# A change to a kernel

A Trainium2 kernel in Tile for eight cores. Each change is traced through the code before it is run; then its result is given, and at the end why.

## The inputs

From the reference program:

~~~python
kernel_name = 'mk_decoder_preln_d1_seqx_r4_e0db53'
~~~

The reference program's inputs, by name, type and shape, before any split over the cores:

~~~text
x: bfloat16 [64, 128, 512]
ctx_2048: bfloat16 [64, 128, 512]
L0_attn_in_proj_w: bfloat16 [2048, 512]
L0_attn_conv_w: bfloat16 [1024, 1, 4]
L0_attn_conv_b: bfloat16 [1024]
L0_attn_x_proj_w: bfloat16 [160, 1024]
L0_attn_dt_proj_w: bfloat16 [1024, 128]
L0_attn_dt_proj_b: bfloat16 [1024]
L0_attn_A_log: bfloat16 [1024, 16]
L0_attn_D: bfloat16 [1024]
L0_attn_out_proj_w: bfloat16 [512, 1024]
L0_xattn_w_in: bfloat16 [384, 128]
L0_xattn_b_in: bfloat16 [384]
L0_xattn_w_out: bfloat16 [128, 128]
L0_xattn_b_out: bfloat16 [128]
L0_xattn_w_ct: bfloat16 [128, 128]
L0_xattn_b_ct: bfloat16 [128]
L0_ffn_router_w: bfloat16 [8, 512]
L0_ffn_down_w: bfloat16 [8, 16, 512]
L0_ffn_up_w: bfloat16 [8, 512, 16]
~~~

## The kernel

This version passes the check below. Parts that the changes do not touch are left out, as marked.

~~~python
import concourse.bass as bass
from concourse import mybir
from concourse.masks import make_identity
F32 = mybir.dt.float32
BF = mybir.dt.bfloat16
AF = mybir.ActivationFunctionType
ALU = mybir.AluOpType
AX = mybir.AxisListType
PSUM = bass.MemoryType.PSUM
L = 128
H = 512
NI = 8
NS = 16
EPS = 1e-5
GROUPS = [1, 2, 2, 2, 1]
BIG = 1e28
NEG = -1e30
def input_shard_spec():
    ax = ("core_a", "core_b", "hbm")
    return {"x": (ax, None, None), "ctx_2048": (ax, None, None)}
class K:
# ... lines 22 to 28 stand in the diff
        if self.tail and self.rot % 5 < 3:
            return self.dbp.tile(shape, dt, tag="dbx", name="pt")
        return self.mp.tile(shape, dt, tag="mp", name="pm")
    def transposes(self, dst, blocks, copies):
        nc = self.nc
        for i in range(0, len(blocks), 8):
            ps = self.pp(dt=BF)
            grp = blocks[i : i + 8]
            for k, blk in enumerate(grp):
# ... lines 38 to 43 stand in the diff
        self.nc.sync.dma_start(out=x[:], in_=self.ins["x"][self.b0[g] : self.b0[g] + nb].rearrange("b l h -> l b h"))
        return x
    def setup(self, S0):
        nc, ins, C, F, P = self.nc, self.ins, self.cp, self.fp, self.big
        self.ident = C.tile([128, 128], BF, name="ident")
        make_identity(nc, self.ident[:])
        S0["x"] = self.load_x(0)
# ... lines 51 to 60 stand in the diff
            ps = self.pp()
            nc.tensor.matmul(ps[:], wz[:, 0:128], wz[:], start=True, stop=True)
        cw = C.tile([128, NI, 4], BF, name="cw")
        nc.sync.dma_start(out=cw[:], in_=ins["L0_attn_conv_w"].rearrange("(t p) o k -> p t (o k)", p=128))
        pv = C.tile([128, 3, NI], BF, name="pv")
        for j, nm in enumerate(["L0_attn_conv_b", "L0_attn_dt_proj_b", "L0_attn_D"]):
            nc.sync.dma_start(out=pv[:, j, :], in_=ins[nm].rearrange("(t p) -> p t", p=128))
# ... lines 68 to 78 stand in the diff
        self.phalf = C.tile([128, 4], F32, name="phalf")
        nc.gpsimd.memset(self.phalf[:], -0.5)
        self.up = [F.tile([128, 4, 132], BF, name=f"up{i}") for i in range(2)]
        for t in self.up:
            nc.gpsimd.memset(t[:, :, 0:4], 0.0)
        self.cb, self.xpn, self.dwn, self.alog, self.cw = pv, xpn, dwn, alog, cw
    def setup1(self):
        nc, C, F = self.nc, self.cp, self.fp
        self.convd = F.tile([128, NI, 4, 128], BF, name="convd")
        for e, a, b in ((nc.vector, 0, 3), (nc.gpsimd, 3, NI)):
            sh = [128, b - a, 4, 128]
            e.tensor_tensor(self.convd[:, a:b], self.ident[:, None, None, :].broadcast_to(sh),
                            self.cw[:, a:b, :, None].broadcast_to(sh), ALU.mult)
        self.A = C.tile([128, NI, NS], F32, name="A")
        nc.scalar.activation(self.A[:], self.alog[:], AF.Exp)
        self.pvf = C.tile([128, 3, NI], F32, name="pvf")
        nc.vector.tensor_copy(self.pvf[:], self.cb[:])
        nc.vector.tensor_scalar(self.A[:], self.A[:], -1.0, None, ALU.mult)
        dh = C.tile([128, NI], BF, name="dh")
        nc.vector.tensor_scalar(dh[:], self.cb[:, 2, :], 0.5, None, ALU.mult)
        self.dh = dh
        self.Dd = C.tile([128, NI, 128], BF, name="Dd")
    def setup_D(self):
        nc = self.nc
        sh = [128, NI, 128]
        nc.gpsimd.tensor_tensor(self.Dd[:], self.ident[:, None, :].broadcast_to(sh), self.dh[:, :, None].broadcast_to(sh), ALU.mult)
    def w_in(self, c, hb):
        nc = self.nc
        self.transposes(
            self.wiT[:, hb, c * 1024 : (c + 1) * 1024],
            [self.wnat[c][:, t, hb * 128 : hb * 128 + 128] for t in range(8)],
            nc.vector.tensor_copy if hb % 2 == 0 else nc.scalar.copy,
        )
    def w_x(self):
        nc = self.nc
        for half in range(2):
            ps = self.pp(dt=BF)
            w = 128 if half == 0 else 32
            for t in range(8):
                nc.tensor.transpose(ps[:, t * 128 : t * 128 + w], self.xpn[:w, half, t * 128 : t * 128 + 128], self.ident[:w, :w])
            nc.vector.tensor_scalar(
                self.xpT[:, :, half * 128 : half * 128 + w],
# ... lines 121 to 137 stand in the diff
        nc.sync.dma_start(out=wn[:, 3, :], in_=ins["L0_xattn_w_out"][:, :])
        wc = C.tile([128, 128], BF, name="wc")
        nc.sync.dma_start(out=wc[:], in_=ins["L0_xattn_w_ct"][:, :])
        bi = C.tile([128, 6], BF, name="bi")
        nc.sync.dma_start(out=bi[:, 0:3], in_=ins["L0_xattn_b_in"].rearrange("(t p) -> p t", p=128))
        nc.sync.dma_start(out=bi[:, 3:4], in_=ins["L0_xattn_b_out"].rearrange("(t p) -> p t", p=128))
        nc.sync.dma_start(out=bi[:, 4:5], in_=ins["L0_xattn_b_ct"].rearrange("(t p) -> p t", p=128))
        fn = P.tile([128, 3, 512], BF, tag="diagb", name="fn", bufs=4)
        dn, un, rn = fn[:, 0, :], fn[:, 1, :].rearrange("p (h e i) -> p h e i", h=4, e=8), fn[:, 2, :]
        nc.sync.dma_start(out=dn, in_=ins["L0_ffn_down_w"].rearrange("e i h -> (e i) h"))
        for hb in range(4):
            nc.sync.dma_start(out=un[:, hb], in_=ins["L0_ffn_up_w"][:, hb * 128 : hb * 128 + 128, :].rearrange("e p i -> p e i"))
        nc.sync.dma_start(out=rn[:8, :], in_=ins["L0_ffn_router_w"][:, :])
        self.maskB = C.tile([128, 2, 256], BF, name="maskB")
        nc.gpsimd.memset(self.maskB[:], 0.0)
        for s in range(2):
            m = self.maskB[:, s, :]
            nc.gpsimd.affine_select(out=m, in_=m, compare_op=ALU.is_ge, fill=NEG, base=0, pattern=[[1, 256]], channel_multiplier=-1)
            nc.gpsimd.affine_select(out=m, in_=m, compare_op=ALU.is_ge, fill=NEG, base=128, pattern=[[-1, 256]], channel_multiplier=1)
# ... lines 157 to 162 stand in the diff
            nc.gpsimd.memset(t[:, 192:320], 0.0)
# ... lines 164 to 175 stand in the diff
                yield 800
# ... lines 177 to 194 stand in the diff
        nc.vector.tensor_copy(self.bias[:, 4:5], bi[:, 4:5])
        yield 800
        self.dnT = C.tile([128, 4 * 128], BF, name="dnT")
        self.transposes(self.dnT[:], [dn[:, hb * 128 : hb * 128 + 128] for hb in range(4)], nc.vector.tensor_copy)
        self.upT = C.tile([128, 512], BF, name="upT")
        self.transposes(self.upT[:], [un[:, hb].rearrange("p e i -> p (e i)") for hb in range(4)], half)
        yield 800
        self.rT = C.tile([128, 4, 8], BF, name="rT")
        ps = self.pp(dt=BF)
        for hb in range(4):
            nc.tensor.transpose(ps[:, hb * 8 : hb * 8 + 8], rn[:8, hb * 128 : hb * 128 + 128], self.ident[:8, :8])
        nc.vector.tensor_copy(self.rT.rearrange("p a b -> p (a b)"), ps[:, 0:32])
        yield 800
    def ln_stats(self, src):
        nc, S, n = self.nc, self.small, len(src)
# ... lines 210 to 215 left out
        nc.gpsimd.tensor_scalar(rs[:], mv[:, :, 1], EPS, 1.0, ALU.add, ALU.mult)
        nc.gpsimd.tensor_tensor(rs[:], rs[:], self.phalf[:, :n], ALU.pow)
        return mv, rs
    def ln_apply(self, src, dst, st):
        for i in range(len(src)):
            self.nc.vector.tensor_scalar(dst[i], src[i], st[0][:, i, 0:1], st[1][:, i : i + 1], ALU.subtract, ALU.mult)
    def F1(self, g, S):
        nc, F, nb = self.nc, self.fp, GROUPS[g]
# ... lines 224 to 232 left out
        for j in range(nb):
            ps = self.pp(dt=BF)
            for hb in range(4):
# ... lines 236 to 240 left out
        ps = self.pp()
# ... lines 242 to 251 left out
    def F2(self, g, S):
        nc, W, nb = self.nc, self.work, GROUPS[g]
        n, kt = nb * 128, 4 // nb
        for it in range(0, NI + kt, kt):
# ... lines 256 to 261 left out
            if it:
# ... lines 263 to 269 left out
                u = W.tile([128, kt, n], BF, tag="u", name="u", bufs=8)
                self.silu2(u.rearrange("p k n -> p (k n)"), ps2)
                S["u"] += [u[:, k, :] for k in range(kt)]
            pup = up
            yield 2560
    def F3(self, g, S):
        n = GROUPS[g] * 128
        kt = 512 // n
        for it in range(0, NI, kt):
            ps = self.inproj(g, 8 + it, S)
            gs = self.work.tile([128, kt, n], BF, tag="gs", name="gs", bufs=8)
            self.silu2(gs.rearrange("p k n -> p (k n)"), ps)
            S["gs"] += [gs[:, k, :] for k in range(kt)]
            yield 2048
    def F4(self, g, S):
        nc, W, nb = self.nc, self.work, GROUPS[g]
        n = nb * 128
        u = S["u"]
        ps = self.pp()
        for b in range(nb):
            for it in range(NI):
                nc.tensor.matmul(ps[:, b * 32 : b * 32 + 32], u[it][:, b * 128 : b * 128 + 128], self.xpT[:, it, 128:160],
                                 start=it == 0, stop=it == 7)
        bt = W.tile([128, nb, 16], BF, tag="bt", name="bt", bufs=2)
        ctk = W.tile([128, nb, 16], BF, tag="ctk", name="ctk", bufs=2)
        pv = ps[:, 0 : nb * 32].rearrange("p (b t n) -> p b t n", b=nb, t=2)
        nc.vector.tensor_copy(ctk[:], pv[:, :, 1, :])
        nc.vector.tensor_scalar(bt[:], pv[:, :, 0, :], 0.5, None, ALU.mult)
        S["bt"], S["B"] = bt, []
        yield 1200
        ps = self.pp()
        for it in range(NI):
            nc.tensor.matmul(ps[:, :n], self.xpT[:, it, 0:128], u[it], start=it == 0, stop=it == 7)
        pc = self.pp(dt=BF)
        for b in range(nb):
            nc.tensor.transpose(pc[:16, b * 128 : b * 128 + 128], ctk[:, b, :], self.ident[:])
        ts = self.fp.tile([128, n], BF, tag="ts", name="ts", bufs=1)
        nc.vector.tensor_copy(ts[:], ps[:, :n])
        S["ts"] = ts
        ct = self.fp.tile([128, n], BF, tag="ct", name="ct", bufs=1)
# ... lines 310 to 316 stand in the diff
    def diag(self, g, j, S):
        nc = self.nc
        d = self.big.tile([128, NS, 128], BF, tag="diagb", name="diagb", bufs=4)
        nc.gpsimd.tensor_tensor(d[:], self.ident[:, None, :].broadcast_to([128, NS, 128]),
                                S["bt"][:, j, :, None].broadcast_to([128, NS, 128]), ALU.mult)
        S["B"].append(d)
    def F5a(self, g, S):
        nc, W, nb = self.nc, self.work, GROUPS[g]
        n, kt = nb * 128, 4 // nb
        for it in range(0, NI, kt):
            ps = self.pp()
            for k in range(kt):
                pk = ps[:, k * n : k * n + n]
                nc.tensor.matmul(pk, self.ident[:], self.cb[:, 1, it + k : it + k + 1].broadcast_to([128, n]), start=True, stop=False)
                nc.tensor.matmul(pk, self.dwT[:, (it + k) * 128 : (it + k) * 128 + 128], S["ts"][:], start=False, stop=True)
            dt = W.tile([128, 4, 128], BF, tag="dt", name="dt", bufs=8)
            nc.scalar.activation(dt.rearrange("p k l -> p (k l)"), ps[:], AF.Softplus)
            S["dtp"].append(dt)
            S["dt"] += [dt[:, k * nb : k * nb + nb] for k in range(kt)]
        yield 2048 * nb
    def F5b(self, g, S):
        nc, W, nb = self.nc, self.work, GROUPS[g]
        n, kt = nb * 128, 4 // nb
        for it in range(0, NI + kt, kt):
            if it < NI:
                dt = S["dtp"][it // kt]
                du = self.fp.tile([128, 512], BF, tag="du", name="du", bufs=2)
                for k in range(kt):
                    nc.vector.tensor_tensor(du[:, k * n : k * n + n], dt[:, k * nb : k * nb + nb].rearrange("p b l -> p (b l)"), S["u"][it + k], ALU.mult)
                nc.gpsimd.memset(dt[:, :, 0:1], BIG)
            if it > 0:
                ps = self.pp(dt=BF)
                for k in range(4):
                    nc.tensor.transpose(ps[:, k * 128 : k * 128 + 128], pdu[:, k * 128 : k * 128 + 128], self.ident[:])
                duT = W.tile([128, kt, n], BF, tag="duT", name="duT", bufs=8)
                nc.vector.tensor_copy(duT.rearrange("p k n -> p (k n)"), ps[:, 0:512])
                S["duT"] += [duT[:, k, :] for k in range(kt)]
            pdu = du
            yield 800
    def front(self, g, S):
        yield from self.F1(g, S)
        yield from self.F2(g, S)
        yield from self.F4(g, S)
        yield from self.F5a(g, S)
        for j in range(GROUPS[g]):
            self.diag(g, j, S)
# ... lines 363 to 376 stand in the diff
        S = self.S[g]
        self.db[s] = []
        for c in range(2):
            b, n1 = (c, n0) if GROUPS[g] == 2 else (0, n0 + 4 * c)
            db = self.dbp.tile([128, 512], F32, tag="dbx", name="dbx")
            nc.tensor.matmul(db[:], S["duT"][it][:, b * 128 : b * 128 + 128],
                             S["B"][b][:, n1 : n1 + 4, :].rearrange("p n l -> p (n l)"), start=True, stop=True)
            self.db[s].append(db)
    def scans(self, s):
        nc = self.nc
        g, it, n0 = self.slots[s]
        nb, ns = GROUPS[g], 8 // GROUPS[g]
        dA = self.dA.pop(s).rearrange("p b n l -> p (b n l)")
        h = self.big.tile([128, nb, ns, 128], BF, tag="hs", name="hs", bufs=5)
        hf = h.rearrange("p b n l -> p (b n l)")
        for c, db in enumerate(self.db.pop(s)):
            cs = slice(c * 512, c * 512 + 512)
            nc.vector.tensor_tensor_scan(hf[:, cs], dA[:, cs], db[:], 0.0, ALU.mult, ALU.add)
# ... lines 395 to 397 left out
        nc.gpsimd.tensor_tensor(hp, hp, self.S[g]["C"][:, :, n0 : n0 + ns, :].rearrange("p b n l -> p b (n l)"), ALU.mult)
        self.hs[s] = h
    def ysum(self, s):
        nc = self.nc
        g, it, n0 = self.slots[s]
        N, ns = GROUPS[g] * 128, 8 // GROUPS[g]
        S = self.S[g]
        h = self.hs.pop(s)
        if n0 == 0:
            S["y"] = self.yp.tile([128, 512], F32, tag="y", name="y")[:, :N]
            nc.tensor.matmul(S["y"], self.Dd[:, it, :], S["u"][it], start=True, stop=False)
        for n in range(ns):
            nc.tensor.matmul(S["y"], self.ident[:], h[:, :, n, :], start=False, stop=n0 + n == NS - 1)
        if n0 + ns == NS:
            self.gq.append((g, it, S))
    def gate(self, g, it, S):
# ... lines 414 to 454 stand in the diff
        V = self.V[j]
# ... lines 456 to 481 stand in the diff
            ph = hh
            yield 1800
        ps = self.pp(dt=BF)
        for t in range(4):
            nc.tensor.transpose(ps[:, t * 128 : t * 128 + 128], o[:, t].rearrange("p h d -> p (h d)"), self.ident[:])
        oT = W.tile([128, 512], BF, tag="oT", name="oT", bufs=2)
        nc.vector.tensor_copy(oT[:], ps[:, 0:512])
        yield 700
        ps = self.pp()
        nc.tensor.matmul(ps[:], self.wo, oT[:], start=True, stop=True)
        r = W.tile([128, 512], BF, tag="r", name="r", bufs=2)
        nc.scalar.activation(r[:], ps[:], AF.Relu, bias=self.bias[:, 3:4])
        nc.vector.tensor_tensor(r[:], r[:], enc[:], ALU.mult)
        yield 700
        ps = self.pp()
        nc.tensor.matmul(ps[:], self.wc, r[:], start=True, stop=False)
        nc.tensor.matmul(ps[:], self.ident[:], x1[:], start=False, stop=True)
        x2 = W.tile([128, H], BF, tag="x2", name="x2", bufs=4)
        nc.scalar.activation(x2[:], ps[:], AF.Identity, bias=self.bias[:, 4:5])
# ... lines 501 to 509 stand in the diff
            nc.tensor.transpose(ps[:, hb * 128 : hb * 128 + 128], xn[:, hb * 128 : hb * 128 + 128], self.ident[:])
        nc.vector.tensor_copy(S["xT"][:, :, j, :], ps[:, 0:512].rearrange("p (a l) -> p a l", a=4))
        yield 700
    def scores(self, ps, kk, q, hh, mask, segs):
        nc = self.nc
        w = mask.shape[1] * mask.shape[2]
        if not self.tail:
            for k in range(2):
                nc.tensor.matmul(ps[k][:, :w], self.ident[:], mask.rearrange("p a c -> p (a c)"), start=True, stop=False)
        for i, (c0, k0, q0, n) in enumerate(segs):
            for k in range(2):
# ... lines 521 to 527 stand in the diff
            PA, PB = self.PA[j * 2 + k], self.PB[j * 2 + k]
            parts = [
                [(0, PA[:, 0:128]), (1, PB[:, 0, 0:128])],
                [(0, PA[:, 128:256]), (1, PB[:, 0, 128:256]), (2, PB[:, 1, 0:128])],
                [(1, PB[:, 0, 256:384]), (2, PB[:, 1, 128:256]), (3, PA[:, 256:384])],
                [(2, PB[:, 1, 256:384]), (3, PA[:, 384:512])],
            ]
# ... lines 535 to 544 stand in the diff
        N = nb * 128
        psl = self.pp()
        for j in range(nb):
            for hb in range(4):
                nc.tensor.matmul(psl[:, j * 8 : j * 8 + 8], xT[:, hb, j, :], self.rT[:, hb, :], start=hb == 0, stop=hb == 3)
        psh = self.pp()
        for hb in range(4):
            nc.tensor.matmul(psh[:, 0:N], self.dnT[:, hb * 128 : hb * 128 + 128], xT[:, hb].rearrange("p b l -> p (b l)"),
                             start=hb == 0, stop=hb == 3)
# ... lines 554 to 556 left out
        mx = S.tile(sh, F32, tag="mx", name="mx")
        ex = S.tile(sh, F32, tag="ex", name="ex")
        for j in range(nb):
            nc.vector.max(mx[:, j, :], lg[:, j, :])
        nc.vector.tensor_tensor(ex[:], lg[:], mx[:, :, 0:1].broadcast_to(sh), ALU.subtract)
        nc.vector.tensor_tensor(lg[:], lg[:], mx[:, :, 1:2].broadcast_to(sh), ALU.is_ge)
        nc.scalar.activation(ex[:], ex[:], AF.Exp)
        th = W.tile([128, N], BF, tag="thf", name="thf", bufs=1)
        nc.scalar.activation(th[:], psh[:, 0:N], AF.Tanh, scale=0.5)
        a = W.tile([128, N], BF, tag="a", name="a", bufs=1)
        nc.vector.scalar_tensor_tensor(a[:], th[:], 1.0, psh[:, 0:N], ALU.add, ALU.mult)
        yield 800
        sm = S.tile([128, nb], F32, tag="sm", name="sm")
        nc.vector.tensor_reduce(sm[:], ex[:], AX.X, ALU.add)
        nc.vector.reciprocal(sm[:], sm[:])
        nc.vector.tensor_tensor(ex[:], ex[:], lg[:], ALU.mult)
        gb = S.tile([128, nb, 8, 16], BF, tag="gb", name="gb")
        nc.vector.tensor_tensor(ex[:], ex[:], sm[:, :, None].broadcast_to(sh), ALU.mult)
        nc.vector.tensor_copy(gb[:], ex[:, :, :, None].broadcast_to([128, nb, 8, 16]))
        yield 800
        psg = self.pp()
        for j in range(nb):
            nc.tensor.matmul(psg[:, j * 128 : j * 128 + 128], gb[:, j].rearrange("p e i -> p (e i)"), self.ident[:], start=True, stop=True)
        nc.vector.tensor_tensor(a[:], a[:], psg[:, 0:N], ALU.mult)
        yield 800
        for j in range(nb):
# ... lines 583 to 606 stand in the diff
        tc = self.tc
        with (
            tc.tile_pool(name="cp", bufs=1) as self.cp,
            tc.tile_pool(name="big", bufs=1) as self.big,
            tc.tile_pool(name="work", bufs=1) as self.work,
            tc.tile_pool(name="small", bufs=2) as self.small,
            tc.tile_pool(name="fp", bufs=1) as self.fp,
            tc.tile_pool(name="post", bufs=1) as self.post,
            tc.tile_pool(name="dram", bufs=2, space=bass.MemoryType.DRAM) as self.dram,
            tc.tile_pool(name="mp", bufs=4, space=PSUM) as self.mp,
            tc.tile_pool(name="yp", bufs=1, space=PSUM) as self.yp,
# ... lines 618 to 647 stand in the diff
            g = 0
            for s in range(T + 3):
                if s in begin:
                    g, s0 = begin[s], s
# ... lines 652 to 662 stand in the diff
                    self.gate(*self.gq.pop())
# ... lines 664 to 669 stand in the diff
                    if self.slots[s - 3][2] == 0:
                        self.ysum(s - 3)
                    self.ysum(s - 2)
            order.__exit__(None, None, None)
# ... lines 674 to 684 stand in the diff
        self.over, self.done = False, 0
    def run(self, s=None):
        if any(not c.over for c in self.after):
            return
        if s is None:
            k = 1
        elif s < self.a:
            k = 0
        elif self.hard and s >= self.b - 1:
            k = 99
        else:
            want = self.steps * (s - self.a + 1) / max(1, self.b - self.a)
            k = max(0, -(-int(100 * (want - self.done)) // 100))
            if not self.hard:
                k = min(k, 1)
        for _ in range(k):
            if next(self.gen, None) is None:
                self.over = True
                return
            self.done += 1
def drain(gen):
    for _ in gen:
        pass
def kernel(tc, ins, outs):
    K(tc, ins, outs).run()
~~~

## The check

Each version is built for the chip and then run in the instruction-level simulator with its race detector on. The run must end, and the outputs must be finite and agree with the reference within bounds. A version can fail by a data race, a semaphore race, a deadlock, NaN or inf, wrong values, a read of memory that it has not written, or a refusal by the build. The simulator fills memory that was never written with NaN and refuses most reads of bytes that still belong to an earlier tile. Tile gives a tile its slot at its first write; tiles of one tag take their slots in the order in which the code first writes them, while other ready work may be reordered; a deadlock over slots is found when the kernel is built.

## Change 1, to the kernel above

~~~diff
--- before.py
+++ after.py
@@ -22,7 +22,7 @@
     def __init__(self, tc, ins, outs):
         self.tc, self.nc, self.ins, self.out = tc, tc.nc, ins, outs[0]
         self.b0 = [sum(GROUPS[:i]) for i in range(len(GROUPS))]
-        self.tail, self.rot = False, 0
+        self.tail, self.rot, self.held = False, 0, None
     def pp(self, shape=None, dt=F32):
         shape = shape or [128, 512 if dt == F32 else 1024]
         self.rot += 1
@@ -38,6 +38,9 @@
                 nc.tensor.transpose(ps[:, k * 128 : k * 128 + 128], blk, self.ident[:])
             w = len(grp) * 128
             copies(dst[:, i * 128 : i * 128 + w], ps[:, :w])
+    def wst(self, name, a, b):
+        t = self.big.tile([128, 8 * (H + 2)], BF, tag="wst", name=name, bufs=3)
+        return t[:, 0 : a * b].rearrange("p (a b) -> p a b", a=a)
     def load_x(self, g):
         nb = GROUPS[g]
         x = self.fp.tile([128, nb, H], BF, tag="xin", name="xin", bufs=1)
@@ -51,10 +54,11 @@
         wi = ins["L0_attn_in_proj_w"].rearrange("(t p) h -> p t h", p=128)
         self.wnat = []
         for c in range(2):
-            w = P.tile([128, 8, H], BF, tag="wst", name="wnat", bufs=3)
+            w = self.wst("wnat", 8, H)
             self.wnat.append(w)
         for h2 in range(2):
-            nc.scalar.dma_start(out=self.wnat[0][:, h2 * 4 : h2 * 4 + 4, :], in_=wi[:, h2 * 4 : h2 * 4 + 4, :])
+            nc.sync.dma_start(out=self.wnat[0][:, h2 * 4 : h2 * 4 + 4, :], in_=wi[:, h2 * 4 : h2 * 4 + 4, :])
+        nc.scalar.activation(self.ident[:, 0:1], self.ident[:, 0:1], AF.Copy)
         wz = P.tile([128, 512], BF, tag="hs", name="wz", bufs=5)
         nc.vector.memset(wz[:], 0.0)
         for _ in range(18):
@@ -68,11 +72,11 @@
         alog = C.tile([128, NI, NS], BF, name="alog")
         nc.sync.dma_start(out=alog[:], in_=ins["L0_attn_A_log"].rearrange("(t p) n -> p t n", p=128))
         xpn = P.tile([128, 2, 1024], BF, tag="diagb", name="xpn", bufs=4)
-        nc.scalar.dma_start(out=xpn[:, 0, :], in_=ins["L0_attn_x_proj_w"][0:128, :])
-        nc.scalar.dma_start(out=xpn[:32, 1, :], in_=ins["L0_attn_x_proj_w"][128:160, :])
+        nc.sync.dma_start(out=xpn[:, 0, :], in_=ins["L0_attn_x_proj_w"][0:128, :])
+        nc.sync.dma_start(out=xpn[:32, 1, :], in_=ins["L0_attn_x_proj_w"][128:160, :])
         dwn = P.tile([128, NI, 128], BF, tag="diagb", name="dwn", bufs=4)
-        nc.scalar.dma_start(out=dwn[:], in_=ins["L0_attn_dt_proj_w"].rearrange("(t p) r -> p t r", p=128))
-        nc.scalar.dma_start(out=self.wnat[1][:], in_=wi[:, 8:16, :])
+        nc.sync.dma_start(out=dwn[:], in_=ins["L0_attn_dt_proj_w"].rearrange("(t p) r -> p t r", p=128))
+        nc.sync.dma_start(out=self.wnat[1][:], in_=wi[:, 8:16, :])
         self.wiT = F.tile([128, 4, 2048], BF, name="wiT")
         self.xpT = F.tile([128, NI, 160], BF, name="xpT")
         self.dwT = F.tile([128, NI * 128], BF, name="dwT")
@@ -121,17 +125,10 @@
                 ps.rearrange("p (t w) -> p t w", w=128)[:, :, :w], 0.5, None, ALU.mult,
             )
         self.transposes(self.dwT[:], [self.dwn[:, t, :] for t in range(8)], nc.scalar.copy)
-    def late(self):
-        for hb in range(4):
-            self.w_in(1, hb)
-        yield 1000
-        yield from self.F3(0, self.S[0])
-        yield from self.setup2()
     def setup2(self):
         nc, ins, C, P = self.nc, self.ins, self.post, self.big
-        half = lambda o, i: nc.vector.tensor_scalar(o, i, 0.5, None, ALU.mult)
         self.outT = C.tile([128, NI, H], BF, name="outT")
-        on = P.tile([128, 4, 1024], BF, tag="wst", name="on", bufs=3)
+        on = self.wst("on", 4, 1024)
         nc.sync.dma_start(out=on[:], in_=ins["L0_attn_out_proj_w"].rearrange("(t p) i -> p t i", p=128))
         wn = P.tile([128, 4, 128], BF, tag="diagb", name="wn", bufs=4)
         nc.sync.dma_start(out=wn[:, 0:3, :], in_=ins["L0_xattn_w_in"].rearrange("(t p) e -> p t e", p=128))
@@ -157,6 +154,8 @@
         self.maskA = C.tile([128, 2, 192], BF, name="maskA")
         nc.gpsimd.tensor_copy(self.maskA[:, 0, :], self.maskB[:, 0, 64:256])
         nc.gpsimd.tensor_copy(self.maskA[:, 1, :], self.maskB[:, 0, 0:192])
+        self.ones = C.tile([128, 1], BF, name="ones")
+        nc.gpsimd.memset(self.ones[:], 1.0)
         self.PA = [C.tile([128, 640], BF, name=f"PA{i}") for i in range(4)]
         self.PB = [C.tile([128, 2, 384], BF, name=f"PB{i}") for i in range(4)]
         for t in self.PA:
@@ -164,12 +163,22 @@
         for t in self.PB:
             nc.gpsimd.memset(t[:, :, 0:64], 0.0)
             nc.gpsimd.memset(t[:, :, 320:384], 0.0)
+        self.rcall = C.tile([128, 8, 4, 4, 2], F32, name="rcall")
         self.V = [C.tile([128, 32, 17], BF, name=f"V{i}") for i in range(2)]
         for t in self.V:
             nc.gpsimd.memset(t[:, :, 16:17], 1.0)
-        self.wk = C.tile([128, 2, 4, 2, 16], BF, name="wk")
-        nc.gpsimd.memset(self.wk[:], 0.0)
-        yield 800
+        self.late_in = on, wn, wc, bi, dn, un, rn
+    def late(self):
+        for hb in range(0, 4, 2):
+            self.w_in(1, hb)
+            self.w_in(1, hb + 1)
+            yield 1
+        yield from self.F3(0, self.S[0])
+        yield from self.setup3()
+    def setup3(self):
+        nc, C = self.nc, self.post
+        on, wn, wc, bi, dn, un, rn = self.late_in
+        half = lambda o, i: nc.vector.tensor_scalar(o, i, 0.5, None, ALU.mult)
         for it in range(NI):
             self.transposes(self.outT[:, it, :], [on[:, t, it * 128 : it * 128 + 128] for t in range(4)], half)
             if it % 2:
@@ -177,18 +186,13 @@
         self.aw = C.tile([128, 4 * 128], BF, name="aw")
         self.transposes(self.aw[:], [wn[:, t, :] for t in range(4)], nc.vector.tensor_copy)
         aw = self.aw.rearrange("p (t e) -> p t e", t=4)
-        self.wq, self.wv, self.wo, self.wc = aw[:, 0, :], aw[:, 2, :], aw[:, 3, :], wc[:]
-        wkv = aw[:, 1, :].rearrange("p (j two d) -> p j two d", two=2, d=16)
-        for par in range(2):
-            nc.gpsimd.tensor_copy(self.wk[:, par, :, par, :], wkv[:, :, par, :])
+        self.wq, self.wk, self.wv, self.wo, self.wc = aw[:, 0, :], aw[:, 1, :], aw[:, 2, :], aw[:, 3, :], wc[:]
         yield 800
         self.bias = C.tile([128, 6], F32, name="bias")
         nc.vector.tensor_scalar(self.bias[:, 0:1], bi[:, 0:1], 0.25, None, ALU.mult)
-        pm = C.tile([128, 2], F32, name="pm")
+        self.pm = pm = C.tile([128, 2], F32, name="pm")
         idv = self.ident.rearrange("p (j two d) -> p two j d", two=2, d=16)
         nc.vector.tensor_reduce(pm[:], idv, AX.XY, ALU.add)
-        for par in range(2):
-            nc.vector.tensor_tensor(self.bias[:, 1 + par : 2 + par], bi[:, 1:2], pm[:, par : par + 1], ALU.mult)
         ps = self.pp()
         nc.tensor.matmul(ps[:, 0:1], self.wo, bi[:, 2:3], start=True, stop=True)
         nc.vector.tensor_tensor(self.bias[:, 3:4], ps[:, 0:1], bi[:, 3:4], ALU.add)
@@ -310,7 +314,7 @@
         nc.vector.tensor_copy(ct[:16, :], pc[:16, :n])
         cd = self.dram.tile([16, nb, 128], BF, tag="cd", name="cd")
         nc.sync.dma_start(out=cd[:], in_=ct[:16, :].rearrange("p (b l) -> p b l", b=nb))
-        S["C"] = self.big.tile([128, nb, NS, 128], BF, tag="wst", name="crep", bufs=3)
+        S["C"] = self.wst("crep", nb, NS * 128).rearrange("p b (n l) -> p b n l", l=128)
         for j in range(nb):
             nc.sync.dma_start(out=S["C"][:, j], in_=cd[:, j, :][None, :, :].broadcast_to([128, 16, 128]))
         yield 2400
@@ -363,14 +367,17 @@
             yield 100
         yield from self.F5b(g, S)
         yield from self.F3(g, S)
-    def exps(self, s):
+    def exps(self, s, part=(0, 1)):
         nc = self.nc
         g, it, n0 = self.slots[s]
         nb, ns = GROUPS[g], 8 // GROUPS[g]
-        dA = self.big.tile([128, nb, ns, 128], F32, tag="dA", name="dA", bufs=4)
+        if 0 in part:
+            self.dA[s] = self.big.tile([128, nb, ns, 128], F32, tag="dA", name="dA", bufs=4)
+        dA = self.dA[s]
         for n in range(ns):
+            if n * 2 // ns not in part:
+                continue
             nc.scalar.activation(dA[:, :, n, :], self.S[g]["dt"][it], AF.Exp, scale=self.A[:, it, n0 + n : n0 + n + 1])
-        self.dA[s] = dA
     def dbx(self, s):
         nc = self.nc
         g, it, n0 = self.slots[s]
@@ -414,41 +421,44 @@
         yg = S["gs"][it]
         self.nc.vector.tensor_tensor(yg, S["y"], yg, ALU.mult)
         S["yg"].append(yg)
-    def pbatch(self, g, j, S):
+    def pbatch(self, g, j, S, exact=None):
         nc, W, ins = self.nc, self.post, self.ins
-        b = self.b0[g] + j
-        xb = W.tile([128, H], BF, tag="xb", name="xb", bufs=2)
-        nc.sync.dma_start(out=xb[:], in_=ins["x"][b])
+        b = self.b0[g] + j if exact is None else exact
+        if exact is None:
+            xb = W.tile([128, H], BF, tag="xb", name="xb", bufs=2)
+            nc.sync.dma_start(out=xb[:], in_=ins["x"][b])
         enc = W.tile([128, 512], BF, tag="enc", name="enc", bufs=2)
         nc.sync.dma_start(out=enc[:], in_=ins["ctx_2048"][b])
-        ps = self.pp()
-        nc.tensor.matmul(ps[:], self.ident[:], xb[:], start=True, stop=False)
-        for it in range(NI):
-            if it == 4:
-                yield 2400
-            nc.tensor.matmul(ps[:], S["yg"][it][:, j * 128 : j * 128 + 128], self.outT[:, it, :], start=False, stop=it == 7)
         x1 = W.tile([128, H], BF, tag="x1", name="x1", bufs=2)
-        nc.scalar.copy(x1[:], ps[:])
+        if exact is None:
+            ps = self.pp()
+            nc.tensor.matmul(ps[:], self.ident[:], xb[:], start=True, stop=False)
+            for it in range(NI):
+                if it == 4:
+                    yield 2400
+                nc.tensor.matmul(ps[:], S["yg"][it][:, j * 128 : j * 128 + 128], self.outT[:, it, :], start=False, stop=it == 7)
+            nc.scalar.copy(x1[:], ps[:])
+            nc.sync.dma_start(out=self.x1d[b], in_=x1[:])
+        else:
+            nc.sync.dma_start(out=x1[:], in_=self.x1d[b])
         yield 4800
         st = self.ln_stats([x1[:]])
         yield 400
         m = W.tile([128, H], BF, tag="m", name="m", bufs=2)
         self.ln_apply([x1[:]], [m[:]], st)
         yield 300
-        qk = []
-        for w, bc in ((self.wq, 0), (self.wk[:, 0].rearrange("p j t d -> p (j t d)"), 1),
-                      (self.wk[:, 1].rearrange("p j t d -> p (j t d)"), 2)):
-            ps = self.pp()
-            nc.tensor.matmul(ps[:], w, m[:], start=True, stop=True)
-            t = W.tile([128, 512], BF, tag=f"qk{bc}", name="qk", bufs=2)
-            if bc != 1:
-                nc.scalar.activation(t[:], ps[:], AF.Identity, bias=self.bias[:, bc : bc + 1], scale=0.25 if bc == 0 else 1.0)
-            else:
-                nc.vector.tensor_scalar(t[:], ps[:], self.bias[:, 1:2], None, ALU.add)
-            qk.append(t)
-            if bc == 1:
-                yield 1100
-        q = qk[0]
+        ps = self.pp()
+        nc.tensor.matmul(ps[:], self.wq, m[:], start=True, stop=True)
+        q = W.tile([128, 512], BF, tag="q", name="q", bufs=2)
+        nc.scalar.activation(q[:], ps[:], AF.Identity, bias=self.bias[:, 0:1], scale=0.25)
+        ps = self.pp()
+        nc.tensor.matmul(ps[:], self.wk, m[:], start=True, stop=True)
+        k0 = W.tile([128, 512], BF, tag="k0", name="k0", bufs=2)
+        nc.scalar.copy(k0[:], ps[:])
+        yield 1100
+        kz = W.tile([128, 2, 512], BF, tag="kz", name="kz", bufs=2)
+        for par in range(2):
+            nc.vector.tensor_scalar(kz[:, par, :], k0[:], self.pm[:, par : par + 1], None, ALU.mult)
         ps = self.pp()
         for t in range(4):
             nc.tensor.matmul(ps[:, t * 128 : t * 128 + 128], m[:, t * 128 : t * 128 + 128], self.wv, start=True, stop=True)
@@ -456,26 +466,36 @@
         nc.scalar.copy(V[:, :, 0:16], ps.rearrange("p (a d) -> p a d", d=16))
         yield 1100
         o = W.tile([128, 4, 8, 16], BF, tag="o", name="o", bufs=2)
-        for p in range(5):
+        if exact is not None:
+            self.attention_max(o, q, kz, V)
+        for p in range(5 if exact is None else 0):
             if p > 0:
-                self.pv(o, j, ph, V)
+                self.pv(o, b, (j + (p - 1) * (g == len(GROUPS) - 1)) % 2, ph, V)
             if p < 4:
                 hh = [4 * (p // 2) + p % 2 + 2 * k for k in range(2)]
                 psA = [self.pp() for _ in range(2)]
-                self.scores(psA, kk=qk[1 + p % 2], q=q, hh=hh, mask=self.maskA, segs=((0, 0, 0, 192), (192, 384, 320, 192)))
+                self.scores(psA, kk=kz[:, p % 2, :], q=q, hh=hh, mask=self.maskA, segs=((0, 0, 0, 192), (192, 384, 320, 192)))
             if p == 4:
+                if g == len(GROUPS) - 1:
+                    fl = W.tile([128, 2, 256], BF, tag="q", name="fl", bufs=2)
+                    rc = self.rcall.rearrange("p a b c d -> p (a b c d)")
+                    nc.vector.tensor_scalar(fl[:, 0, :], rc, 1e30, None, ALU.is_le)
+                    nc.vector.scalar_tensor_tensor(fl[:, 1, :], rc, 1e-30, fl[:, 0, :], ALU.is_ge, ALU.mult)
+                    nc.vector.tensor_reduce(fl[:, 0, 0:1], fl[:, 1, :], AX.X, ALU.min)
+                    self.flag = fl
                 yield 1600
                 break
+            jj = (j + p * (g == len(GROUPS) - 1)) % 2
             for k in range(2):
-                PA = self.PA[j * 2 + k].rearrange("p (s c) -> p s c", s=2)[:, :, 0:192]
+                PA = self.PA[jj * 2 + k].rearrange("p (s c) -> p s c", s=2)[:, :, 0:192]
                 nc.scalar.activation(PA, psA[k][:, 0:384].rearrange("p (s c) -> p s c", s=2), AF.Exp)
                 if self.tail:
                     nc.vector.tensor_tensor(PA, PA, self.maskA[:], ALU.mult)
             yield 2500 if p else 1400
             psB = [self.pp() for _ in range(2)]
-            self.scores(psB, kk=qk[1 + p % 2], q=q, hh=hh, mask=self.maskB, segs=((0, 128, 64, 256), (256, 256, 192, 256)))
+            self.scores(psB, kk=kz[:, p % 2, :], q=q, hh=hh, mask=self.maskB, segs=((0, 128, 64, 256), (256, 256, 192, 256)))
             for k in range(2):
-                PB = self.PB[j * 2 + k][:, :, 64:320]
+                PB = self.PB[jj * 2 + k][:, :, 64:320]
                 nc.scalar.activation(PB, psB[k].rearrange("p (s c) -> p s c", s=2), AF.Exp)
                 if self.tail:
                     nc.vector.tensor_tensor(PB, PB, self.maskB[:], ALU.mult)
@@ -501,9 +521,15 @@
         S["x2"][j] = x2
         yield 700
         st = self.ln_stats([x2[:]])
+        if exact is None and g == len(GROUPS) - 1:
+            while self.held is None:
+                yield 1
+            self.held()
         yield 700
-        xn = S["ob"][:, j, :]
+        xn = S["ob"][:, j, 0:H]
         self.ln_apply([x2[:]], [xn], st)
+        if exact is None and g == len(GROUPS) - 1:
+            nc.vector.tensor_copy(S["ob"][:, j, H : H + 2], self.flag[:, 0, 0:1].broadcast_to([128, 2]))
         yield 700
         ps = self.pp(dt=BF)
         for hb in range(4):
@@ -521,7 +547,7 @@
                 r = 32 * (hh[k] // 2)
                 nc.tensor.matmul(ps[k][:, c0 : c0 + n], kk[r : r + 32, k0 : k0 + 128], q[r : r + 32, q0 : q0 + n],
                                  start=self.tail, stop=self.tail or i == 1, tile_position=(r, 0))
-    def pv(self, o, j, hh, V):
+    def pv(self, o, b, j, hh, V):
         nc = self.nc
         po = self.pp()[:, 0:136].rearrange("p (q k d) -> p q k d", q=4, k=2)
         for k, h in enumerate(hh):
@@ -535,10 +561,52 @@
             for qt, pl in enumerate(parts):
                 for i, (kt, pt) in enumerate(pl):
                     nc.tensor.matmul(po[:, qt, k, :], pt, V[:, kt * 8 + h, :], start=i == 0, stop=i == len(pl) - 1)
-        rc = self.small.tile([128, 4, 2], F32, tag="rc", name="rc", bufs=4)
-        nc.vector.reciprocal(rc[:], po[:, :, :, 16])
+        rc = self.rcall[:, b, hh[0] // 4 * 2 + hh[0] % 2]
+        nc.vector.reciprocal(rc, po[:, :, :, 16])
         nc.vector.tensor_tensor(o[:, :, hh[0] : hh[1] + 1 : 2, :], po[:, :, :, 0:16],
                                 rc[:, :, :, None].broadcast_to([128, 4, 2, 16]), ALU.mult)
+    def attention_max(self, o, q, kz, V):
+        nc, S = self.nc, self.small
+        for h in range(8):
+            r = 32 * (h // 2)
+            for qt in range(4):
+                ps = self.pp()
+                nc.tensor.matmul(ps[:], self.ident[:], self.maskq[:, qt, :], start=True, stop=False)
+                nc.tensor.matmul(ps[:], q[r : r + 32, qt * 128 : qt * 128 + 128], kz[r : r + 32, h % 2, :],
+                                 start=False, stop=True, tile_position=(r, 0))
+                mx = S.tile([128, 1], F32, tag="rmax", name="rmax", bufs=2)
+                nc.vector.tensor_reduce(mx[:], ps[:], AX.X, ALU.max)
+                nc.vector.tensor_scalar(mx[:], mx[:], -1.0, None, ALU.mult)
+                P = self.big.tile([128, 2, 512], BF, tag="hs", name="P", bufs=5)
+                nc.scalar.activation(P[:, 0, :], ps[:], AF.Exp, bias=mx[:])
+                pt = self.pp(dt=BF)
+                for kt in range(4):
+                    nc.tensor.transpose(pt[:, kt * 128 : kt * 128 + 128], P[:, 0, kt * 128 : kt * 128 + 128], self.ident[:])
+                nc.vector.tensor_copy(P[:, 1, :], pt[:, 0:512])
+                po = self.pp()
+                for kt in range(4):
+                    nc.tensor.matmul(po[:, 0:17], P[:, 1, kt * 128 : kt * 128 + 128], V[:, kt * 8 + h, :], start=kt == 0, stop=kt == 3)
+                nc.vector.reciprocal(mx[:], po[:, 16:17])
+                nc.vector.tensor_scalar(o[:, qt, h, :], po[:, 0:16], mx[:], None, ALU.mult)
+    def guard(self):
+        nc, tc, C = self.nc, self.tc, self.small
+        ps = self.pp()
+        nc.tensor.matmul(ps[:1, 0:8], self.ones[:], self.flags, start=True, stop=True)
+        cnt = C.tile([128, 1], mybir.dt.int32, tag="cnt", name="cnt")
+        nc.vector.tensor_reduce(cnt[:1, :], ps[:1, 0:8], AX.X, ALU.min)
+        rows = nc.values_load(cnt[:1, :], min_val=0, max_val=128)
+        with tc.If(rows < 128, preferred_fallthrough_block=False):
+            self.maskq = self.wst("maskq", 4, 512)
+            nc.gpsimd.memset(self.maskq, 0.0)
+            for qt in range(4):
+                m = self.maskq[:, qt, :]
+                nc.gpsimd.affine_select(out=m, in_=m, compare_op=ALU.is_ge, fill=NEG, base=64 - 128 * qt, pattern=[[1, 512]], channel_multiplier=-1)
+                nc.gpsimd.affine_select(out=m, in_=m, compare_op=ALU.is_ge, fill=NEG, base=64 + 128 * qt, pattern=[[-1, 512]], channel_multiplier=1)
+            for b in range(8):
+                S = dict(b=b)
+                self.post_tiles(0, S)
+                drain(self.pbatch(0, 0, S, exact=b))
+                drain(self.ffn(0, S))
     def ffn(self, g, SS):
         nc, W, S = self.nc, self.post, self.small
         xT, ob, nb = SS["xT"], SS["ob"], GROUPS[g]
@@ -583,24 +651,42 @@
             ps = self.pp()
             nc.tensor.matmul(ps[:], self.ident[:], SS["x2"][j][:], start=True, stop=False)
             nc.tensor.matmul(ps[:], a[:, j * 128 : j * 128 + 128], self.upT[:], start=False, stop=True)
-            nc.scalar.copy(ob[:, j, :], ps[:])
-        self.send(g, ob)
+            nc.scalar.copy(ob[:, j, 0:H], ps[:])
+        if g == len(GROUPS) - 2:
+            self.held = lambda: self.send(g, ob, self.b0[g])
+        else:
+            self.send(g, ob, SS.get("b", self.b0[g]))
         yield 800
-    def send(self, g, ob):
+    def send(self, g, ob, b0):
         nc, tc, nb = self.nc, self.tc, GROUPS[g]
-        every = self.dram.tile([8, 128, nb * H], BF, tag="every", name="every", bufs=5)
-        with tc.collective(replica_groups=[list(range(8))], shared_outs=[every[:]], sems=1) as cc:
-            (recv,) = cc.sems
-            inc = cc.remote_dma_broadcast_einops(every[:], ob.rearrange("p a f -> p (a f)"), remote_sem=recv, repeat="R p f -> S R p f")
-            cc.wait_inc(recv, inc, acquire=[every[:]])
+        dst = self.out.rearrange("(r b) l h -> b r l h", b=8)
+        if g < len(GROUPS) - 2:
+            every = self.dram.tile([8, 128, nb * H], BF, tag="every", name="every", bufs=5)
+            with tc.collective(replica_groups=[list(range(8))], shared_outs=[every[:]], sems=1) as cc:
+                (recv,) = cc.sems
+                inc = cc.remote_dma_broadcast_einops(every[:], (ob.rearrange("p a f -> p (a f)"))[:, 0 : nb * H], remote_sem=recv, repeat="R p f -> S R p f")
+                cc.wait_inc(recv, inc, acquire=[every[:]])
+            for j in range(nb):
+                nc.sync.dma_start(out=dst[b0 + j], in_=every[:, :, j * H : (j + 1) * H])
+            return
         for j in range(nb):
-            nc.sync.dma_start(out=self.out.rearrange("(r b) l h -> b r l h", b=8)[self.b0[g] + j],
-                              in_=every[:, :, j * H : (j + 1) * H])
+            w = H if g < len(GROUPS) - 1 else H + 2
+            every = self.wst("every", 8, w)
+            if w > H:
+                self.flags = every[:, :, H]
+            with tc.collective(replica_groups=[list(range(8))], shared_outs=[every], sems=1) as cc:
+                (recv,) = cc.sems
+                inc = cc.remote_dma_broadcast_einops(every, ob[:, j, 0:w], remote_sem=recv, repeat="R p f -> S p R f")
+                cc.wait_inc(recv, inc, acquire=[every])
+            nc.sync.dma_start(out=dst[b0 + j].rearrange("r l h -> l r h"), in_=every[:, :, 0:H])
+    def post_tiles(self, g, S):
+        nb = GROUPS[g]
+        S["ob"] = self.post.tile([128, nb, H + 2 if nb == 1 else H], BF, tag="ob", name="ob", bufs=1)
+        S["xT"] = self.post.tile([128, 4, nb, 128], BF, tag="xT", name="xT", bufs=1)
+        S["x2"] = [None] * nb
     def post_chains(self, g, a, b):
         S, nb = self.S[g], GROUPS[g]
-        S["ob"] = self.post.tile([128, nb, H], BF, tag="ob", name="ob", bufs=1)
-        S["xT"] = self.post.tile([128, 4, nb, 128], BF, tag="xT", name="xT", bufs=1)
-        S["x2"] = [None] * nb
+        self.post_tiles(g, S)
         js = [Chain(self.pbatch(g, j, S), 22, a + 3 + 7 * j, b - 4 + 9 * j) for j in range(nb)]
         return js + [Chain(self.ffn(g, S), 5, after=js)]
     def run(self):
@@ -618,30 +704,36 @@
             tc.tile_pool(name="dbp", bufs=3, space=PSUM) as self.dbp,
         ):
             ng = len(GROUPS)
+            self.x1d = self.dram.tile([8, 128, H], BF, name="x1d", bufs=1)
             self.S = S = [dict(u=[], gs=[], dt=[], dtp=[], duT=[], yg=[]) for _ in range(ng)]
             self.dA, self.hs, self.db, self.gq = {}, {}, {}, []
             self.slots = [(g, it, n0) for g in range(ng) for it in range(NI) for n0 in range(0, NS, 8 // GROUPS[g])]
+            ET = mybir.EngineType
+            order = tc.manual_schedule(engines={ET.PE, ET.Activation, ET.DVE, ET.Pool})
+            order.__enter__()
             self.setup(S[0])
             drain(self.F1(0, S[0]))
-            self.setup1()
             for hb in range(4):
                 self.w_in(0, hb)
+            self.setup1()
+            self.setup_D()
+            self.setup2()
             drain(self.F2(0, S[0]))
             self.w_x()
             drain(self.F4(0, S[0]))
+            first = self.front(1, S[1])
+            next(first)
             for j in range(GROUPS[0]):
                 self.diag(0, j, S[0])
             drain(self.F5a(0, S[0]))
             drain(self.F5b(0, S[0]))
-            self.setup_D()
+            for _ in range(3):
+                next(first)
             T = len(self.slots)
             chains, begin, s0 = [], {}, 0
             for g in range(ng):
                 begin[s0] = g
                 s0 += 16 * GROUPS[g]
-            ET = mybir.EngineType
-            order = tc.manual_schedule(engines={ET.PE, ET.Activation, ET.DVE, ET.Pool})
-            order.__enter__()
             self.exps(0)
             self.exps(1)
             self.dbx(0)
@@ -652,11 +744,14 @@
                     if g == 0:
                         chains.append(Chain(self.late(), 13, 0, 13, True))
                     if g + 1 < ng:
-                        chains.append(Chain(self.front(g + 1, S[g + 1]), 27 if GROUPS[g + 1] == 2 else 18, s, s + 16 * GROUPS[g] - 3, True))
+                        chains.append(Chain(self.front(g + 1, S[g + 1]) if g else first, (27 if g else 23) if GROUPS[g + 1] == 2 else 18, s, s + 16 * GROUPS[g] - 3, True))
+                if s == T - 1:
+                    last = self.post_chains(ng - 1, 0, 0)
+                    last[0].run()
                 if s == s0 + 3 and g > 0:
                     chains += self.post_chains(g - 1, s0, s0 + 16 * GROUPS[g])
                 if s + 2 < T:
-                    self.exps(s + 2)
+                    self.exps(s + 2, (0,))
                 if s < T:
                     self.scans(s)
                 elif self.gq:
@@ -664,6 +759,8 @@
                 for c in chains:
                     c.run(s)
                 chains = [c for c in chains if not c.over]
+                if s + 2 < T:
+                    self.exps(s + 2, (1,))
                 if s + 1 < T:
                     self.dbx(s + 1)
                 if 2 <= s < T + 2 and self.slots[s - 2][2]:
@@ -674,11 +771,12 @@
             self.tail = True
             for m in (self.maskA, self.maskB):
                 self.nc.scalar.activation(m[:], m[:], AF.Exp)
-            chains += self.post_chains(ng - 1, 0, 0)
+            chains += last
             while chains:
                 for c in chains:
                     c.run()
                 chains = [c for c in chains if not c.over]
+            self.guard()
 class Chain:
     def __init__(self, gen, steps, a=0, b=0, hard=False, after=()):
         self.gen, self.steps, self.a, self.b, self.hard, self.after = gen, steps, a, b, hard, after
~~~

### Trace

1. The diff, hunk by hunk.
- `__init__`: adds `self.held`.
- `wst`: one helper for tag "wst", bufs=3, 8*514 bf16 = 8224 bytes. It serves `wnat`, `on`, `crep`, the SBUF `every` and `maskq`.
- `setup`: scalar DMAs move to sync; an in-place Copy on `ident[:, 0:1]` is added.
- `setup2` now only loads, memsets and builds the masks, and adds `ones` and `rcall`; `setup3` holds the transposes. `late` gets two `w_in` steps.
- Padded `wk` and the K bias go; `pm` is kept.
- `exps` is split in halves.
- `pbatch`: saves x1 to `x1d`, builds `k0` and `kz`, records reciprocals, makes `fl`, and has an `exact` mode.
- `attention_max`, `guard`, `send` and `post_tiles` are new or rewritten; `ob` is 514 wide when nb=1.
- `run`: manual order now covers setup; four steps of `front(1)` run early; the last `pbatch` takes one step at s == T-1; `guard` ends the kernel.

2. Helper views. `crep` takes nb*2048 elements, at most 4096 of 4112, and `(n l)` with l=128 gives [128, nb, 16, 128], as before. `every` with w=514 uses exactly 4112. `on` uses 4096. All fit.

3. Does "wst" run out under fixed engine order? First writes: wnat0, wnat1, on, crep0, crep1. `self.w_in(0, hb)` is the last reader of wnat0 and precedes F4(0), so crep0 gets that slot. wnat1 is read in `late` at s=0 and s=1. Front(1) has 4 steps taken and wants 23(s+1)/13 more, so its F4 is several slots later. `on` is released at s=7, in group 0, before crep2. Later creps follow dead ones. Closed.

4. Tag "diagb", 4 slots: xpn, dwn, wn, fn. `w_x` frees xpn and dwn before diag(0,0). Group 1 needs two more tiles: dwn's slot serves one, and the second waits for wn, whose last read is the `aw` transpose.
   - `late` takes one step per slot: w_in at s=0,1; F3 at 2,3; outT at 4 to 7; aw at 8.
   - If F1 has 7 yields (27 steps less the printed ones), both diags are emitted at s=6, so Pool stalls there. Does PE need stalled Pool work before the aw transposes? Up to that point PE has issued ysum(5), and hp(5) and hp(6) precede the diag on Pool. hp(7) is first needed by a ysum at s=9 or later. DVE writes h7 and h8 with five "hs" slots, while h5 is released. PE reaches aw, wn is freed, Pool continues. A stall, no cycle.

5. F1(1) starts before F3(0), which reads group 0's normalised input. Would F1(1) overwrite it? A tile with bufs=1 would block F1(1) on a later PE read, and F2(1) could then close a cycle. The lines that allocate that tile are left out, so this stays an open risk. Nothing printed shows a failure.

6. K without bias: q·b_k is constant along the keys of one query, so softmax drops it. `pm` reduces the identity over (j, d), giving 1 where (p//16)%2 equals par. `kz[:, par, :]` therefore zeroes the other head of each 32-row block. Scores use `kz[:, p % 2, :]` with hh = 4*(p//2)+p%2+2k, whose parity is p%2. p=0 gives heads 0, 2; p=3 gives 5, 7. Bias columns 1, 2 and 5 are unwritten and no longer read. Closed.

7. `exps` halves: with ns=8, n*2//8 is 0 for n=0..3 and 1 for 4..7; with ns=4 the split is 2 and 2. Both run at slot s for s+2, and `scans` pops dA at s+2. The crossing to group 1 reads its dt at s=14, after the hard end at s=12. Closed.

8. Early last step, s == T-1 = s0+15. It reads `yg` 0..3 of group 4; the scans are on it=7, so those gates are issued. Its `ps` stays open over the yield, leaving three "mp" slots; at p<4 `psA` is read by exp before `psB` is allocated, so three suffice.

9. Three batches with bufs=2. Non-hard chains move one step per slot: group 3 j=0 has 16 steps after the loop, j=1 has 9, the last has 1. `enc` of the last waits for j=0's step 17, in tail round 1. That load sits on sync, outside the ordered engines. The last's x1 is written in step 2, round 1, while j=0 still reads its x1 in step 18, round 2. Does ACT block? The order has been exited, so step 18, which needs only r, x1 and a PSUM slot, may be scheduled ahead. Closed.

10. PA reuse: the last uses jj=(0+p)%2. Its p=1 writes PA[2], PA[3] in step 9, round 8. Group 3 j=1 does its final pv in step 15, round 6. V[0] is rewritten in round 5, after j=0's step 15. `pv` gets (j+p-1)%2, matching the written pair.

11. `rcall` index: hh[0]//4*2 + hh[0]%2 runs 0,1,2,3; shape [128,4,2] matches. All eight batches are written before `fl` in the last's step 15, round 14. `fl` is [128,2,256] bf16 in tag "q", the size of q. The reduce is a min, so no accumulation in bf16. Reads of `fl[:, 1, :]` and the write to `fl[:, 0, 0:1]` are disjoint.

12. `held`: set by ffn(3) after both js end, about round 17; the last waits with `while self.held is None`. `held()` sends ob3 before `ln_apply` first writes ob4, and tag "ob" has one slot. The read of ob3 precedes that write. Had it followed, a slot cycle could arise if that read depended on the write; it does not. xT3 is likewise finished.

13. `send`: groups 0 to 2 slice `[:, 0 : nb * H]`, 512 or 1024. Groups 3 and 4 use three SBUF tiles [128, 8, w]; all creps are dead after scan T-1. "S p R f" matches partition, source, element. ob columns 512:514 get the flag, and `nc.scalar.copy(ob[:, j, 0:H], ...)` leaves them. Output `r l h -> l r h` matches `every[:, :, 0:H]`.

14. `guard`: lhsT `ones` [128,1] and rhs `flags` [128,8] give [1,8] counts, at most 128; the min goes to int32. DVE reads PSUM and writes SBUF, as the Trainium skill's PSUM page allows. Every core holds all eight flags, so all take the same branch and the collectives inside pair up. Sound denominators give 128 and skip it. `maskq` is first written after `flags` is read. `x1d` is written for every b; `attention_max` uses the additive `maskq`, not the exponentiated masks. Output WAW and the branch's semaphores are left to Tile's tracking.

15. Space: kz/k0/q against three qk tags adds 2048 bytes, rcall 1024, wst 96; wk saves 512 and rc 128. Growth is under 3 KiB; the total cannot be formed.

16. Weighing: no printed line leads to a failure. The riskiest new access is writing the single "ob" slot for group 4, closed by `self.held()` ahead of `ln_apply`. The remaining doubts are F1's left-out tile depth (deadlock), and the build or semaphore treatment of collectives in the branch. The forecast is a pass.

Verdict before the run: it passes the check (chance of passing: 70 in 100).

### Result

The version passed the check.

## Why change 1 passed

A near version deadlocked:

~~~text
concourse.bass_interp.DeadlockException: Deadlock detected!
Tile ob_5347 (needed by I-6175, InstTensorScalarPtr from kernel.py::225) is waiting for a slot of tag 'ob' (without tag= or offset=, a tile's tag is its name) of pool 'post' (bufs=1); all of that tag's slots are held by ob_5895.
If the tiles on a line above must be live at the same time, raise bufs= for their tag or give some of them another tag.
Core 0, ins I-6218, InstMatmult from kernel.py::533 deadlocked waiting for instruction I-6175, InstTensorScalarPtr from kernel.py::225 to complete in instruction I-6218
[cut]
~~~

From that version to this one:

~~~diff
--- before.py
+++ after.py
@@ -482,5 +482,6 @@
                     nc.vector.tensor_scalar(fl[:, 0, :], rc, 1e30, None, ALU.is_le)
                     nc.vector.scalar_tensor_tensor(fl[:, 1, :], rc, 1e-30, fl[:, 0, :], ALU.is_ge, ALU.mult)
-                    nc.vector.tensor_reduce(S["ob"][:, 0, H : H + 1], fl[:, 1, :], AX.X, ALU.min)
+                    nc.vector.tensor_reduce(fl[:, 0, 0:1], fl[:, 1, :], AX.X, ALU.min)
+                    self.flag = fl
                 yield 1600
                 break
@@ -528,4 +529,6 @@
         xn = S["ob"][:, j, 0:H]
         self.ln_apply([x2[:]], [xn], st)
+        if exact is None and g == len(GROUPS) - 1:
+            nc.vector.tensor_copy(S["ob"][:, j, H : H + 2], self.flag[:, 0, 0:1].broadcast_to([128, 2]))
         yield 700
         ps = self.pp(dt=BF)
@@ -593,5 +596,5 @@
         nc.vector.tensor_reduce(cnt[:1, :], ps[:1, 0:8], AX.X, ALU.min)
         rows = nc.values_load(cnt[:1, :], min_val=0, max_val=128)
-        with tc.If(rows < 129, preferred_fallthrough_block=False):
+        with tc.If(rows < 128, preferred_fallthrough_block=False):
             self.maskq = self.wst("maskq", 4, 512)
             nc.gpsimd.memset(self.maskq, 0.0)
@@ -680,6 +683,4 @@
         nb = GROUPS[g]
         S["ob"] = self.post.tile([128, nb, H + 2 if nb == 1 else H], BF, tag="ob", name="ob", bufs=1)
-        if nb == 1:
-            self.nc.gpsimd.memset(S["ob"][:, 0, H : H + 2], 1.0)
         S["xT"] = self.post.tile([128, 4, nb, 128], BF, tag="xT", name="xT", bufs=1)
         S["x2"] = [None] * nb
~~~

The place most likely to break is the single "ob" slot. `last = self.post_chains(ng - 1, 0, 0)` creates group 4's tile at s == T-1, before group 3 has written its own `ob`. This is safe because the slot goes to a tile at its first write, which is the rule given for Tile. Group 4 now first writes `ob` in `ln_apply`, after `while self.held is None` and `self.held()`. By then `ffn` of group 3 has filled its tile and the send that reads it is issued. `self.flag = fl` keeps the early flag in a "q" tile, and the copy into columns 512 and 513 follows `ln_apply`.

The near version ran `memset(S["ob"][:, 0, H : H + 2], 1.0)` inside `post_tiles`, so group 4 took the only slot at T-1. The message fits: ob_5347 (group 3, the earlier number) waits in I-6175 from `ln_apply`, and the slot is held by ob_5895 (group 4). Group 4 cannot release it before its own send, which comes after `held()`, which needs group 3's tile. Dropping the memset alone would leave the `tensor_reduce` into `S["ob"]` at p == 4, in tail round 14. That is ahead of `held()` but after group 3's first write in round 4, so group 4 would wait for group 3's slot and not the reverse. Whether that deadlocks was not run.

On a chip. No chip run of this version is shown, and a pass in the simulator leaves that open.

The trace in hindsight. The forecast was right. Step 12 decided it: it names the slot and the ordering line. The reversal it warns of, group 3's send after group 4's first write, is not the one in the near version, where group 4's first write came before group 3's own; that the former would also close a cycle is not shown. It does not mention that group 4's tile is created before group 3's first write, so safety rests on slots being given at first write. Step 12's "about round 17" recounts to round 16 on the printed yields: j=1 has 9 steps before the tail and ends its 22nd in round 13, and `ffn` sets `held` in its fourth step. Step 5 rested on left-out F1 lines; the pass rules out that deadlock. Step 14 left the branch to Tile's tracking; the build accepts its collectives, but the arm's execution in this version is not shown.

To carry over. When a chain's tiles are created early and their tag has one slot, find each tile's first write, including small memsets and flag columns, and check that it comes after the earlier tile's writes and last read.
